# A change to a kernel

A Trainium2 kernel in raw Bass for eight cores. Each change is traced through the code before it is run; then its result is given, and at the end why.

## The inputs

From the reference program:

~~~python
kernel_name = 'mk_seq_postln_d1_jaxref_1024_752de4'
def setup_inputs(seed: int = 0):
    np.random.seed(seed)
    _w = jnp.asarray
    def _L0_attn_setup():
        import jax, jax.numpy as jnp
        import numpy as np
        D_MODEL = 1024
        B, S = (4, 4096)
        def _linear_scan(x_scan, a):
            def combine(l, r):
                al, xl = l
                ar, xr = r
                return (al * ar, ar * xl + xr)
            _, h = jax.lax.associative_scan(combine, (a, x_scan), axis=1)
            return h
        key = jax.random.key(seed)
        ks = jax.random.split(key, 4)
        scale = 1.0 / np.sqrt(D_MODEL)
        return {'x': jax.random.normal(ks[0], (B, S, D_MODEL), dtype=jnp.float32), 'Wg': jax.random.normal(ks[1], (D_MODEL, D_MODEL), dtype=jnp.float32) * scale, 'bg': jnp.zeros((D_MODEL,), dtype=jnp.float32), 'Wv': jax.random.normal(ks[2], (D_MODEL, D_MODEL), dtype=jnp.float32) * scale, 'bv': jnp.zeros((D_MODEL,), dtype=jnp.float32), 'Wd': jax.random.normal(ks[3], (D_MODEL, D_MODEL), dtype=jnp.float32) * scale, 'bd': jnp.ones((D_MODEL,), dtype=jnp.float32)}
    _L0_attn_in = _L0_attn_setup()
    def _L0_ffn_setup():
        import jax, jax.numpy as jnp
        import numpy as np
        DIM = 1024
        def _reference_tuple_inner(x, W_r, W_k, W_v, mu_r, mu_k):
            B, T, C = x.shape
            x_prev = jnp.concatenate([jnp.zeros((B, 1, C), x.dtype), x[:, :-1, :]], axis=1)
            xr = mu_r * x + (1.0 - mu_r) * x_prev
            xk = mu_k * x + (1.0 - mu_k) * x_prev
            r = jax.nn.sigmoid(jnp.einsum('btc,dc->btd', xr, W_r))
            k = jnp.einsum('btc,dc->btd', xk, W_k)
            k_act = jnp.square(jax.nn.relu(k))
            out = r * jnp.einsum('btc,dc->btd', k_act, W_v)
            new_state = x[:, -1, :]
            return (out, new_state)
        key = jax.random.key(seed)
        ks = jax.random.split(key, 6)
        B, T, C = (8, 2048, DIM)
        x = jax.random.normal(ks[0], (B, T, C), dtype=jnp.float32)
        s = 1.0 / np.sqrt(C)
        W_r = jax.random.uniform(ks[1], (C, C), jnp.float32, -s, s)
        W_k = jax.random.uniform(ks[2], (C, C), jnp.float32, -s, s)
        W_v = jax.random.uniform(ks[3], (C, C), jnp.float32, -s, s)
        mu_r = jax.random.uniform(ks[4], (C,), jnp.float32)
        mu_k = jax.random.uniform(ks[5], (C,), jnp.float32)
        return {'x': x, 'W_r': W_r, 'W_k': W_k, 'W_v': W_v, 'mu_r': mu_r, 'mu_k': mu_k}
    _L0_ffn_in = _L0_ffn_setup()
    _d = {
        "L0_attn_x": _L0_attn_in["x"],
        "L0_attn_Wg": _L0_attn_in["Wg"],
        "L0_attn_bg": _L0_attn_in["bg"],
        "L0_attn_Wv": _L0_attn_in["Wv"],
        "L0_attn_bv": _L0_attn_in["bv"],
        "L0_attn_Wd": _L0_attn_in["Wd"],
        "L0_attn_bd": _L0_attn_in["bd"],
        "L0_ffn_W_r": _L0_ffn_in["W_r"],
        "L0_ffn_W_k": _L0_ffn_in["W_k"],
        "L0_ffn_W_v": _L0_ffn_in["W_v"],
        "L0_ffn_mu_r": _L0_ffn_in["mu_r"],
        "L0_ffn_mu_k": _L0_ffn_in["mu_k"],
    }
    _x0 = _d["L0_attn_x"]
    _d["L0_attn_x"] = jax.random.normal(jax.random.fold_in(jax.random.key(seed), 1), (8, 4096, 1024), dtype=_x0.dtype)
    del _x0
    return _d
~~~

## The kernel

This version passes the check below. Parts that the changes do not touch are left out, as marked.

~~~python
import contextlib
import numpy as np
import concourse.bass as bass
import concourse.mybir as mybir
from concourse.bass_utils import run_bass_kernel_spmd
F32 = mybir.dt.float32
BF16 = mybir.dt.bfloat16
AF = mybir.ActivationFunctionType
ALU = mybir.AluOpType
D = 1024
NB = 8
T = 8
N = 512
SEQ = T * N
EPS = 1e-5
LAST = T - 1
H = N // 2
UNITS = [(t, k) for t in range(T) for k in range(NB)]
UIDX = {tk: u for u, tk in enumerate(UNITS)}
NU = len(UNITS)
NSLOT = NU + NB * T
END = NSLOT
STAT_AT = {t: 8 * t + 11 for t in range(T)}
STAT_AT.update({T + t: NU + 8 * t + (11 if t < T - 2 else 10) for t in range(T - 1)})
Q_STATS = {s: q for q, s in STAT_AT.items()}
Q_FIRST = {s + 1: q for q, s in STAT_AT.items()}
Q_SECOND = {s + 2: q for q, s in STAT_AT.items()}
Q_THIRD = {s + 3: q for q, s in STAT_AT.items()}
Q_FOURTH = {s + 4: q for q, s in STAT_AT.items()}
SUM_AT = {}
SQ_AT = {}
# ... lines 32 to 51 left out
MIX_AT = {}
# ... lines 53 to 56 left out
W_AT = {20 + 3 * i: (i // 4, i % 4) for i in range(12)}
ZUSE = {t: (t % 2, t // 2 + 1) for t in range(T)}
def build_nc():
    nc = bass.Bass("TRN2", target_bir_lowering=False)
    xt = nc.dram_tensor("xt", [T, 2, 128, 4 * N], F32, kind="ExternalInput").ap()
    wg_d = nc.dram_tensor("wg", [NB, 128, 1024], F32, kind="ExternalInput").ap()
    wv_d = nc.dram_tensor("wv", [NB, 128, 1024], F32, kind="ExternalInput").ap()
    wd_d = nc.dram_tensor("wd", [NB, 128, 1024], F32, kind="ExternalInput").ap()
    wr_d = nc.dram_tensor("wr", [NB, 128, 1024], F32, kind="ExternalInput").ap()
    wk_d = nc.dram_tensor("wk", [NB, 128, 1024], F32, kind="ExternalInput").ap()
    wo_d = nc.dram_tensor("wvf", [NB, 128, 1024], F32, kind="ExternalInput").ap()
    bpk_d = nc.dram_tensor("bpk", [128, 40], F32, kind="ExternalInput").ap()
    yt = nc.dram_tensor("yt", [T, 128, NB * N], F32, kind="ExternalOutput").ap()
    y1d = nc.dram_tensor("y1d", [128, NB * SEQ], F32, kind="Internal").ap()
    y1d3 = y1d.rearrange("p (k n) -> p k n", k=NB)
    es = contextlib.ExitStack()
    with es:
        def sb(name, shape, dt, stack=es):
            return stack.enter_context(nc.sbuf_tensor(name, shape, dt))
# ... lines 76 to 85 left out
        zs = sb("zs", [128, 4 * N], BF16)
        zq = sb("zq", [128, 4 * N], F32)
        acc = sb("acc", [128, 2 * N], F32)
        zqs = sb("zqs", [128, N], BF16)
        var = sb("var", [128, N], F32)
        bpk = sb("bpk_s", [128, 40], F32)
        ones = sb("ones", [128, 128], BF16)
        carry = sb("carry", [128, NB], F32)
        eps = sb("eps", [128, 1], F32)
        part_a = contextlib.ExitStack()
        wgb = sb("wgb", [128, 8192], BF16, part_a)
        wvb = sb("wvb", [128, 8192], BF16, part_a)
        wdb = sb("wdb", [128, 8192], BF16, part_a)
        xres = sb("xres", [128, 4 * N], F32, part_a)
        sg = sb("sg", [128, 2 * N], F32, part_a)
        aa = sb("aa", [128, 2 * N], F32, part_a)
        part_a.close()
        rb = [sb("r0", [128, NB * N], F32), sb("r1", [128, NB * N], F32)]
        kab = [sb("kab0", [128, NB * N], BF16), sb("kab1", [128, NB * N], BF16)]
# ... lines 105 to 107 left out
        bank = [es.enter_context(nc.psum_tensor(f"b{i}", [128, N], F32)) for i in range(6)]
        psm = es.enter_context(nc.psum_tensor("psm", [128, N], F32))
        psq = es.enter_context(nc.psum_tensor("psq", [128, N], F32))
        def sem(name):
            return es.enter_context(nc.semaphore(name))
# ... lines 113 to 121 left out
        s_yo = [[sem(f"y{i}_out{h}") for h in range(2)] for i in range(2)]
        s_trio, s_grp, s_stat = sem("trio"), sem("grp"), sem("stat")
        s_sg, s_tv, s_sd = sem("sg_done"), sem("tv_done"), sem("sd_done")
        s_msq, s_rs, s_zq = sem("msq"), sem("rs"), sem("zq_done")
        s_rl, s_kab, s_r = sem("rl_done"), sem("kab_done"), sem("r_done")
        s_xs, s_scan, s_var, s_sub, s_app = sem("xs"), sem("scan"), sem("var_done"), sem("sub"), sem("app")
        s_myk, s_myr, s_xk, s_xr, s_om = sem("muy_k"), sem("muy_r"), sem("xk_mix"), sem("xr_mix"), sem("om")
        s_aff, s_car, s_z, s_zs, s_res = sem("aff"), sem("car"), sem("z_add"), sem("zs_done"), sem("res_add")
        s_rend, s_zsv, s_end_st, s_end_sq = sem("res_end"), sem("zs_end"), sem("end_stat"), sem("end_msq")
        s_end_var, s_end_ln, s_end_rs = sem("end_var"), sem("end_ln"), sem("end_rs")
        s_end_sub, s_end_app, s_end_out = sem("end_sub"), sem("end_app"), sem("end_out")
        s_omu, s_zero = sem("omu"), sem("y1_zero")
        s_add1, s_add2, s_add3, s_zqs = sem("sq_add1"), sem("sq_add2"), sem("sq_add3"), sem("zqs_done")
        block = es.enter_context(nc.Block())
        zqb = zq[:, :].bitcast(BF16)
        xf = y1a[:, 0:NB * N]
        y1buf = [y1a, z0]
        xk = [xra, xbf[1]]
        xr = [xbf[0], xrb]
        xin = [xbf[0], xbf[1], xra]
        def blk(t, k):
            return t[:, k * N:(k + 1) * N]
        def ring(t, i, n):
            return t[:, (i % n) * N:(i % n + 1) * N]
        def zcols(q, lo, hi):
            if q >= T:
                return rb[(q - T) % 2][:, lo * N:hi * N]
            return (z0, z1)[ZUSE[q][0]][:, lo * N:hi * N]
        def z3(q, h):
            return zcols(q, 4 * h, 4 * h + 4).rearrange("p (k n) -> p k n", k=4)
        def y1now(t, k):
            return y1buf[t % 2][:, k * (N + 1) + 1:(k + 1) * (N + 1)]
        def half1(k, h):
            first = k * (N + 1) + 1 + h * H
            return y1buf[LAST % 2][:, first:first + H]
        def y1prev(t, k):
            return y1buf[t % 2][:, k * (N + 1):k * (N + 1) + N]
        rend = rb[LAST % 2]
        endv = var
        pm = (psm, bank[(24 * LAST + 32) % 6])
        pq = (psq, bank[(24 * LAST + 33) % 6])
        def cols(h):
            return slice(h * H, (h + 1) * H)
        def half(t, k, h):
            return t[:, k * N + h * H:k * N + (h + 1) * H]
        def halves(t, k, n, h):
            return t[:, k * N:(k + n) * N].rearrange("p (k n) -> p k n", k=n)[:, :, h * H:(h + 1) * H]
        def over4(t):
            return bass.AP(t, 0, [[N, 128], [0, 4], [1, H]])
        mean4 = bass.AP(psm, 0, [[N, 128], [0, 4], [1, N]])
        rstd4 = bass.AP(psq, 0, [[N, 128], [0, 4], [1, N]])
        def wt(w, k, kc):
            return w[:, (k * 8 + kc) * 128:(k * 8 + kc + 1) * 128]
        @block.sync
        def _(sp):
            for k in range(NB):
                sp.dma_start(out=blk(xf, k), in_=xt[0, k // 4][:, (k % 4) * N:(k % 4 + 1) * N]).then_inc(s_xf[k], 16)
            sp.dma_start(out=bpk[:, :], in_=bpk_d).then_inc(s_bpk, 16)
            def load_res(u):
                t, k = UNITS[u]
                sp.wait_ge(s_z, u - 3 if u >= 12 else u - 7)
                sp.dma_start(out=ring(xres, u, 4), in_=xt[t, k // 4][:, (k % 4) * N:(k % 4 + 1) * N]).then_inc(s_xres[u % 4], 16)
            def load_y1(t, k):
                b, n = ZUSE[t]
                sp.wait_ge(s_st[b][k // 4], 16 * n)
                if t == 0:
                    sp.wait_ge(s_zero, 1)
                    sp.dma_start(out=y1now(0, k), in_=y1d3[:, k, 0:N]).then_inc(s_y1[k], 16)
                    return
                b, n = ZUSE[t - 1]
                sp.wait_ge(s_st[b][k // 4], 16 * n)
                if t == 1:
                    sp.wait_ge(s_st[0][0], 16 * ZUSE[6][1])
                    sp.wait_ge(s_st[0][1], 16 * ZUSE[6][1])
                else:
                    sp.wait_ge(s_res, 8 * (t - 2) + k + 1)
                sp.dma_start(out=y1buf[t % 2][:, k * (N + 1):(k + 1) * (N + 1)],
                             in_=y1d3[:, k, t * N - 1:(t + 1) * N]).then_inc(s_y1[k], 16)
            def store(q, h):
                sp.wait_ge(s_app, 2 * q + h + 1)
                if q < T:
                    sp.dma_start(out=y1d3[:, 4 * h:4 * h + 4, q * N:(q + 1) * N],
                                 in_=z3(q, h)).then_inc(s_st[ZUSE[q][0]][h], 16)
                else:
                    sp.dma_start(out=yt[q - T][:, 4 * h * N:(4 * h + 4) * N],
                                 in_=zcols(q, 4 * h, 4 * h + 4)).then_inc(s_yo[(q - T) % 2][h], 16)
            for s in range(END):
                if 8 <= s + 3 < NU:
                    load_res(s + 3)
                if s in Q_THIRD:
                    store(Q_THIRD[s], 0)
                if s in Q_FOURTH:
                    store(Q_FOURTH[s], 1)
                if s == 44:
                    for k in range(NB):
                        load_y1(0, k)
                if s == NU - 1:
                    for k in range(NB):
                        load_y1(1, k)
                if s >= NU + 7:
                    t, j = (s - NU - 7) // 8 + 2, (s - NU - 7) % 8
                    if t < T and j < 3:
                        for k in ((0, 1), (2, 3, 4), (5, 6, 7))[j]:
                            load_y1(t, k)
            yl = yt[LAST].rearrange("p (k n) -> p k n", k=NB)
            for h in range(2):
                for j in range(2):
                    sp.wait_ge(s_end_app, 2 * h + j + 1)
                    sp.dma_start(out=yl[:, 4 * j:4 * j + 4, cols(h)],
                                 in_=halves(rend, 4 * j, 4, h)).then_inc(s_end_out, 16)
            for i in range(2):
                for h in range(2):
                    sp.wait_ge(s_yo[i][h], 16 * (T // 2 - i))
            sp.wait_ge(s_end_out, 64)
        @block.gpsimd
        def _(g):
            def load_x(t, h):
                if t >= 3:
                    last = UIDX[(t - 3, NB - 1)]
                    g.wait_ge(s_trio, 3 * last + 3)
                g.dma_start(out=xin[t % 3][:, 4 * h * N:(4 * h + 4) * N], in_=xt[t, h]).then_inc(s_xbf[t % 3], 16)
            def load_wa(k):
                cols = slice(k * 1024, (k + 1) * 1024)
                g.dma_start(out=wgb[:, cols], in_=wg_d[k]).then_inc(s_wa[k][0], 16)
                g.dma_start(out=wvb[:, cols], in_=wv_d[k]).then_inc(s_wa[k][1], 16)
                g.dma_start(out=wdb[:, cols], in_=wd_d[k]).then_inc(s_wa[k][2], 16)
            load_wa(0)
            g.wait_ge(s_xf[4], 16)
            for k in range(1, 4):
                load_wa(k)
            def affine(u):
                g.wait_ge(s_sd, u + 1)
                g.tensor_scalar(out=ring(aa, u, 2), in0=ring(aa, u, 2), scalar1=0.998, scalar2=0.001,
                                op0=ALU.mult, op1=ALU.add).then_inc(s_aff, 1)
            def z_add(u):
                t, k = UNITS[u]
                g.wait_ge(s_scan, u + 1)
                zb = zcols(t, k, k + 1)
                g.tensor_copy(out=carry[:, k:k + 1], in_=zb[:, N - 1:N]).then_inc(s_car, 1)
                g.wait_ge(s_car, u + 1)
                if t == 0:
                    residual = blk(xf, k)
                else:
                    g.wait_ge(s_xres[u % 4], 16 * (u // 4 - 1))
                    residual = ring(xres, u, 4)
                g.tensor_tensor(out=zb, in0=zb, in1=residual, op=ALU.add).then_inc(s_z, 1)
            def pair_sum(q, k):
                if q < T:
                    g.wait_ge(s_z, UIDX[(q, 4 + k)] + 1)
                else:
                    g.wait_ge(s_res, 8 * (q - T) + 4 + k + 1)
                if q >= 1:
                    g.wait_ge(s_stat, q)
                g.tensor_tensor(out=blk(zs, k), in0=zcols(q, k, k + 1), in1=zcols(q, 4 + k, 5 + k),
                                op=ALU.add).then_inc(s_zs, 1)
            def res_add(t, k):
                g.wait_ge(s_om, 8 * t + k + 1)
                zb = blk(rb[t % 2], k)
                g.tensor_tensor(out=zb, in0=zb, in1=y1now(t, k), op=ALU.add).then_inc(s_res, 1)
            for s in range(END):
                if s < NU:
# ... lines 283 to 298 left out
                if s == 12:
                    g.wait_ge(s_z, 8)
                    g.memset(bass.AP(y1a, 0, [[NB * (N + 1), 128], [N + 1, NB]]), 0.0).then_inc(s_zero, 1)
                if s in W_AT:
                    of, c = W_AT[s]
                    cols_c = slice(c * 2048, (c + 1) * 2048)
                    if of == 0:
                        g.dma_start(out=wrb[:, cols_c].rearrange("p (k n) -> p k n", k=2), in_=wr_d[2 * c:2 * c + 2].rearrange("k p n -> p k n")).then_inc(s_wr, 16)
                    elif of == 1:
                        g.dma_start(out=wob[:, cols_c].rearrange("p (k n) -> p k n", k=2), in_=wo_d[2 * c:2 * c + 2].rearrange("k p n -> p k n")).then_inc(s_wo, 16)
                    else:
                        g.dma_start(out=wkb[:, cols_c].rearrange("p (k n) -> p k n", k=2), in_=wk_d[2 * c:2 * c + 2].rearrange("k p n -> p k n")).then_inc(s_wk, 16)
            def res_half(j):
                h, k = j // 8, j % 8
                g.wait_ge(s_om, 8 * LAST + j + 1)
                zb = half(rend, k, h)
                g.tensor_tensor(out=zb, in0=zb, in1=half1(k, h), op=ALU.add).then_inc(s_res, 1)
            def pair_half(h, k):
                g.wait_ge(s_res, 8 * LAST + 8 * h + 4 + k + 1)
                g.tensor_tensor(out=half(zs, k, h), in0=half(rend, k, h), in1=half(rend, 4 + k, h),
                                op=ALU.add).then_inc(s_zs, 1)
            for h in range(2):
                for k in range(NB - h):
                    res_half(8 * h + k)
                    if h == 1 and 4 <= k < 6:
                        pair_half(h, k - 4)
        @block.scalar
        def _(a):
            a.wait_ge(s_bpk, 16)
            a.wait_ge(s_const, 4)
            def evac(u):
                t, k = UNITS[u]
                b = 3 * (u % 2)
                if u >= 2:
                    a.wait_ge(s_scan, u - 1)
                a.wait_ge(s_trio, 3 * u + 1)
# ... lines 335 to 342 left out
            def square(q, p):
                if q < T:
                    a.wait_ge(s_z, UIDX[(q, 2 * p + 1)] + 1)
                else:
                    a.wait_ge(s_res, 8 * (q - T) + 2 * p + 2)
                if p >= 2:
                    a.wait_ge(s_add1, q + 1)
                elif q >= 1:
                    a.wait_ge(s_zqs, q)
                a.activation(out=zq[:, (p % 2) * 2 * N:(p % 2 + 1) * 2 * N], in_=zcols(q, 2 * p, 2 * p + 2),
                             func=AF.Square).then_inc(s_zq, 1)
            def square_mean(q):
                a.wait_ge(s_stat, q + 1)
                a.activation(out=var[:, :], in_=psm[:, :], func=AF.Square).then_inc(s_msq, 1)
            def rstd(q):
                a.wait_ge(s_var, q + 1)
                a.activation(out=var[:, :], in_=var[:, :], func=AF.Ln, bias=eps[:, 0:1]).then_inc(s_msq, 1)
                a.wait_ge(s_msq, 2 * q + 2)
                a.activation(out=psq[:, :], in_=var[:, :], func=AF.Exp, scale=-0.5).then_inc(s_rs, 1)
            def relu(n):
                t, k = n // 8, n % 8
                gidx = 24 * t + k
                a.wait_ge(s_grp, gidx + 1)
                if n >= 2:
                    a.wait_ge(s_kab, n - 1)
                else:
                    a.wait_ge(s_scan, NU)
                a.activation(out=ring(rl, n, 2), in_=bank[gidx % 6][:, :], func=AF.Relu).then_inc(s_rl, 1)
            def relu_square(n):
                t, k = n // 8, n % 8
                a.wait_ge(s_rl, n + 1)
                if t >= 2:
                    a.wait_ge(s_grp, 24 * (t - 2) + 24)
                a.activation(out=blk(kab[t % 2], k), in_=ring(rl, n, 2), func=AF.Square).then_inc(s_kab, 1)
            def gate(n):
                t, k = n // 8, n % 8
                gidx = 24 * t + 8 + k
                a.wait_ge(s_grp, gidx + 1)
                if t >= 2:
                    a.wait_ge(s_yo[t % 2][k // 4], 16 * (t // 2))
                a.activation(out=blk(rb[t % 2], k), in_=bank[gidx % 6][:, :], func=AF.Sigmoid).then_inc(s_r, 1)
            def muy_k(t, k):
                a.wait_ge(s_y1[k], 16 * (t + 1))
                if t == 1 and k < 2:
                    a.wait_ge(s_xr, 8)
                elif 8 * t + k >= 2:
                    a.wait_ge(s_xk, 8 * t + k - 1)
                a.activation(out=ring(muy, k, 2), in_=y1now(t, k), func=AF.Copy,
                             scale=bpk[:, 32 + k:33 + k]).then_inc(s_myk, 1)
            def muy_r(t, k):
                a.wait_ge(s_y1[k], 16 * (t + 1))
                if t == 0 and k < 2:
                    a.wait_ge(s_xk, 8)
                elif t == 1 and k < 2:
                    a.wait_ge(s_scan, NU)
                else:
                    a.wait_ge(s_xr, 8 * t + k - 1)
                a.activation(out=ring(muy2 if t else muy, k, 2), in_=y1now(t, k), func=AF.Copy,
                             scale=bpk[:, 24 + k:25 + k]).then_inc(s_myr, 1)
            for s in range(END):
                if s in Q_FIRST:
# ... lines 404 to 419 left out
                if NU - 15 <= s < NU - 7:
                    muy_k(0, s - NU + 15)
                if NU - 7 <= s < NU + 1:
                    muy_r(0, s - NU + 7)
                for t, k in MIX_AT.get(s, ()):
                    muy_k(t, k)
                    muy_r(t, k)
                if s in Q_FIRST:
                    rstd(Q_FIRST[s])
            def square_half(h, k, n, added, count):
                a.wait_ge(added, count)
                if h == 0 and k == 0:
                    a.wait_ge(s_stat, 2 * T - 1)
                a.activation(out=halves(zqb, k, n, h), in_=halves(rend, k, n, h), func=AF.Square).then_inc(s_zq, 1)
            def statistics(h):
                a.wait_ge(s_end_st, h + 1)
                a.activation(out=endv[:, cols(h)], in_=pm[h][:, 0:H], func=AF.Square).then_inc(s_end_sq, 1)
                a.wait_ge(s_end_var, h + 1)
                a.activation(out=endv[:, cols(h)], in_=endv[:, cols(h)], func=AF.Ln,
                             bias=eps[:, 0:1]).then_inc(s_end_ln, 1)
                a.wait_ge(s_end_ln, h + 1)
                a.activation(out=pq[h][:, 0:H], in_=endv[:, cols(h)], func=AF.Exp,
                             scale=-0.5).then_inc(s_end_rs, 1)
            for k in range(0, NB, 2):
                square_half(0, k, 2, s_res, 8 * LAST + k + 2)
            statistics(0)
            for k in range(0, 6, 2):
                square_half(1, k, 2, s_res, 8 * LAST + 8 + k + 2)
            square_half(1, 6, 1, s_res, 8 * LAST + 8 + 7)
            square_half(1, 7, 1, s_rend, 1)
            statistics(1)
        @block.vector
        def _(v):
            v.memset(ones[:, :], 1.0 / D).then_inc(s_const, 1)
            v.memset(zs[:, 0:N], 0.0).then_inc(s_const, 1)
            v.memset(carry[:, :], 0.0).then_inc(s_const, 1)
            v.memset(eps[:, :], EPS).then_inc(s_const, 1)
            for k in range(NB):
                v.wait_ge(s_xf[k], 16)
                v.tensor_copy(out=blk(xbf[0], k), in_=blk(xf, k)).then_inc(s_xc, 1)
            v.wait_ge(s_bpk, 16)
            v.wait_ge(s_const, 4)
            v.tensor_scalar(out=omu[:, :], in0=bpk[:, 24:40], scalar1=-1.0, scalar2=1.0,
                            op0=ALU.mult, op1=ALU.add).then_inc(s_omu, 1)
            v.wait_ge(s_omu, 1)
            def product(u):
                b = 3 * (u % 2)
                v.wait_ge(s_sg, u + 1)
                v.wait_ge(s_tv, u + 1)
                v.tensor_tensor(out=ring(sg, u, 2), in0=ring(sg, u, 2), in1=bank[b + 1][:, :],
                                op=ALU.mult).then_inc(s_xs, 1)
            def scan(u):
                t, k = UNITS[u]
                v.wait_ge(s_aff, u + 1)
                v.wait_ge(s_xs, u + 1)
                if t >= 1:
                    v.wait_ge(s_car, UIDX[(t - 1, k)] + 1)
                b, n = ZUSE[t]
                if n >= 2:
                    v.wait_ge(s_st[b][k // 4], 16 * (n - 1))
                v.tensor_tensor_scan(out=zcols(t, k, k + 1), data0=ring(aa, u, 2), data1=ring(sg, u, 2),
                                     initial=carry[:, k:k + 1], op0=ALU.mult, op1=ALU.add).then_inc(s_scan, 1)
            def variance(q):
                v.wait_ge(s_msq, 2 * q + 1)
                v.tensor_tensor(out=var[:, :], in0=psq[:, :], in1=var[:, :],
                                op=ALU.subtract).then_inc(s_var, 1)
            def centre(q, h):
                v.wait_ge(s_zs, 4 * q + 4)
                v.wait_ge(s_zq, 4 * q + 4)
                v.tensor_tensor(out=z3(q, h), in0=z3(q, h), in1=mean4, op=ALU.subtract).then_inc(s_sub, 1)
            def scale(q, h):
                v.wait_ge(s_rs, q + 1)
                v.wait_ge(s_sub, 2 * q + h + 1)
                v.tensor_tensor(out=z3(q, h), in0=z3(q, h), in1=rstd4, op=ALU.mult).then_inc(s_app, 1)
            def add_first(q):
                v.wait_ge(s_zq, 4 * q + 2)
                v.tensor_tensor(out=acc[:, :], in0=zq[:, 0:2 * N], in1=zq[:, 2 * N:4 * N],
                                op=ALU.add).then_inc(s_add1, 1)
            def add_second(q):
                v.wait_ge(s_zq, 4 * q + 4)
                v.tensor_tensor(out=zq[:, 0:2 * N], in0=zq[:, 0:2 * N], in1=zq[:, 2 * N:4 * N],
                                op=ALU.add).then_inc(s_add2, 1)
            def add_third(q):
                v.wait_ge(s_add2, q + 1)
                v.tensor_tensor(out=acc[:, :], in0=acc[:, :], in1=zq[:, 0:2 * N], op=ALU.add).then_inc(s_add3, 1)
                v.wait_ge(s_add3, q + 1)
                if q >= 1:
                    v.wait_ge(s_stat, q)
                v.tensor_tensor(out=zqs[:, :], in0=acc[:, 0:N], in1=acc[:, N:2 * N],
                                op=ALU.add).then_inc(s_zqs, 1)
            def mix_k(t, k):
                v.wait_ge(s_myk, 8 * t + k + 1)
                if t == 0:
                    v.wait_ge(s_zero, 1)
                if t < 2:
                    v.wait_ge(s_trio, 3 * UIDX[((5, 7)[t], NB - 1)] + 3)
                else:
                    v.wait_ge(s_grp, 24 * (t - 2) + 8)
                v.scalar_tensor_tensor(out=blk(xk[t % 2], k), in0=y1prev(t, k), scalar=omu[:, 8 + k:9 + k],
                                       in1=ring(muy, k, 2), op0=ALU.mult, op1=ALU.add).then_inc(s_xk, 1)
            def mix_r(t, k):
                v.wait_ge(s_myr, 8 * t + k + 1)
                if t == 0:
                    v.wait_ge(s_trio, 3 * UIDX[(6, NB - 1)] + 3)
                elif t == 1:
                    v.wait_ge(s_z, NU)
                else:
                    v.wait_ge(s_grp, 24 * (t - 2) + 16)
                v.scalar_tensor_tensor(out=blk(xr[t % 2], k), in0=y1prev(t, k), scalar=omu[:, k:k + 1],
                                       in1=ring(muy2 if t else muy, k, 2), op0=ALU.mult,
                                       op1=ALU.add).then_inc(s_xr, 1)
            def gated(t, k):
                gidx = 24 * t + 16 + k
                v.wait_ge(s_r, 8 * t + k + 1)
                v.wait_ge(s_grp, gidx + 1)
                zb = blk(rb[t % 2], k)
                v.tensor_tensor(out=zb, in0=zb, in1=bank[gidx % 6][:, :], op=ALU.mult).then_inc(s_om, 1)
            for s in range(END):
                if s in ADD1_AT and s < NU + 8:
# ... lines 539 to 569 left out
                if NU - 7 <= s < NU + 1:
                    mix_r(0, s - NU + 7)
                for t, k in MIX_AT.get(s, ()):
                    mix_k(t, k)
                    mix_r(t, k)
            def gated_half(j):
                h, k = j // 8, j % 8
                v.wait_ge(s_r, 8 * LAST + k + 1)
                v.wait_ge(s_grp, 24 * LAST + 16 + j + 1)
                zb = half(rend, k, h)
                v.tensor_tensor(out=zb, in0=zb, in1=bank[(24 * LAST + 16 + j) % 6][:, 0:H],
                                op=ALU.mult).then_inc(s_om, 1)
            def variance_half(h):
                v.wait_ge(s_end_sq, h + 1)
                v.tensor_tensor(out=endv[:, cols(h)], in0=pq[h][:, 0:H], in1=endv[:, cols(h)],
                                op=ALU.subtract).then_inc(s_end_var, 1)
            def centre_half(h, j):
                zb = halves(rend, 4 * j, 4, h)
                v.tensor_tensor(out=zb, in0=zb, in1=over4(pm[h]), op=ALU.subtract).then_inc(s_end_sub, 1)
            def scale_half(h, j):
                v.wait_ge(s_end_rs, h + 1)
                v.wait_ge(s_end_sub, 2 * h + j + 1)
                zb = halves(rend, 4 * j, 4, h)
                v.tensor_tensor(out=zb, in0=zb, in1=over4(pq[h]), op=ALU.mult).then_inc(s_end_app, 1)
            def pair_first(k):
                v.wait_ge(s_res, 8 * LAST + 4 + k + 1)
                if k == 0:
                    v.wait_ge(s_stat, 2 * T - 1)
                v.tensor_tensor(out=half(zs, k, 0), in0=half(rend, k, 0), in1=half(rend, 4 + k, 0),
                                op=ALU.add).then_inc(s_zsv, 1)
            for j in range(6):
                gated_half(j)
            for j in range(6, 10):
                gated_half(j)
                pair_first(j - 6)
            gated_half(10)
            variance_half(0)
            gated_half(11)
            centre_half(0, 0)
            gated_half(12)
            centre_half(0, 1)
            gated_half(13)
            scale_half(0, 0)
            gated_half(14)
            gated_half(15)
            v.wait_ge(s_om, 8 * LAST + 16)
            v.tensor_tensor(out=half(rend, 7, 1), in0=half(rend, 7, 1), in1=half1(7, 1),
                            op=ALU.add).then_inc(s_rend, 1)
            v.wait_ge(s_res, 8 * LAST + 15)
            v.tensor_tensor(out=half(zs, 2, 1), in0=half(rend, 2, 1), in1=half(rend, 6, 1),
                            op=ALU.add).then_inc(s_zsv, 1)
            v.wait_ge(s_rend, 1)
            v.tensor_tensor(out=half(zs, 3, 1), in0=half(rend, 3, 1), in1=half(rend, 7, 1),
                            op=ALU.add).then_inc(s_zsv, 1)
            scale_half(0, 1)
            variance_half(1)
            centre_half(1, 0)
            centre_half(1, 1)
            scale_half(1, 0)
            scale_half(1, 1)
        @block.tensor
        def _(p):
            p.wait_ge(s_const, 4)
            for _ in range(36):
                p.matmul(out=psm[:, :], lhsT=ones[:, :], rhs=zs[:, 0:N], start=True, stop=True)
            def trio(u):
                t, k = UNITS[u]
                b = 3 * (u % 2)
                if u == 0:
# ... lines 639 to 659 left out
            def group(t, i):
# ... lines 661 to 663 left out
                if old < 0:
                    u = NU - 2 + gidx // 3
                    p.wait_ge((s_sg, s_xs, s_sd)[gidx % 3], u + 1)
                else:
                    p.wait_ge((s_rl, s_r, s_om)[old % 24 // 8], 8 * (old // 24) + old % 8 + 1)
                w = (wkb, wrb, wob)[kind]
                rhs = (xk[t % 2], xr[t % 2], kab[t % 2])[kind]
# ... lines 671 to 682 left out
            def stats(q):
                if q >= 1:
                    p.wait_ge(s_app, 2 * q)
                for k in range(4):
                    p.wait_ge(s_zs, 4 * q + k + 1)
                    p.matmul(out=psm[:, :], lhsT=ones[:, :], rhs=blk(zs, k), start=(k == 0), stop=(k == 3))
                p.wait_ge(s_zqs, q + 1)
                p.matmul(out=psq[:, :], lhsT=ones[:, :], rhs=zqs[:, :], start=True, stop=True).then_inc(s_stat, 1)
            for s in range(END):
# ... lines 692 to 700 left out
            def out_half(j):
                h, k = j // 8, j % 8
                gidx = 24 * LAST + 16 + j
                if j < 6:
                    p.wait_ge(s_r, 8 * LAST + j + 3)
                else:
                    p.wait_ge(s_om, 8 * LAST + j - 5)
                for kc in range(NB):
                    if j == 0:
                        p.wait_ge(s_kab, 8 * LAST + kc + 1)
                    mm = p.matmul(out=bank[gidx % 6][:, 0:H], lhsT=wt(wob, k, kc), rhs=half(kab[LAST % 2], kc, h),
                                  start=(kc == 0), stop=(kc == NB - 1))
                mm.then_inc(s_grp, 1)
            def stat_half(h):
                if h == 0:
                    p.wait_ge(s_app, 2 * (2 * T - 1))
                else:
                    p.wait_ge(s_om, 8 * LAST + 12)
                sums = 4 * (2 * T - 1)
                for k in range(NB - 2 * h):
                    p.wait_ge(s_zq, sums + 4 * h + k // 2 + 1)
                    p.matmul(out=pq[h][:, 0:H], lhsT=ones[:, :], rhs=half(zqb, k, h), start=(k == 0),
                             stop=(k == NB - 1))
                for k in range(4):
                    if h == 0:
                        p.wait_ge(s_zsv, k + 1)
                    elif k < 2:
                        p.wait_ge(s_zs, sums + k + 1)
                    else:
                        p.wait_ge(s_zsv, 4 + k - 1)
                    mm = p.matmul(out=pm[h][:, 0:H], lhsT=ones[:, :], rhs=half(zs, k, h), start=(k == 0),
                                  stop=(k == 3))
                for k in range(NB - 2 * h, NB):
                    p.wait_ge(s_zq, sums + 4 + k - 2)
                    mm = p.matmul(out=pq[h][:, 0:H], lhsT=ones[:, :], rhs=half(zqb, k, h), start=False,
                                  stop=(k == NB - 1))
                mm.then_inc(s_end_st, 1)
            for j in range(11):
                out_half(j)
# ... lines 740 to 744 left out
def slab_lin(w):
    return np.ascontiguousarray(
        np.asarray(w, np.float32).reshape(8, 128, 8, 128)
        .transpose(2, 1, 0, 3).reshape(NB, 128, 1024))
def kernel(L0_attn_x, L0_attn_Wg, L0_attn_bg, L0_attn_Wv, L0_attn_bv, L0_attn_Wd,
           L0_attn_bd, L0_ffn_W_r, L0_ffn_W_k, L0_ffn_W_v, L0_ffn_mu_r, L0_ffn_mu_k):
    x = np.asarray(L0_attn_x, dtype=np.float32)
    B = x.shape[0]
# ... lines 753 to 765 left out
    in_maps = []
    for b in range(B):
        m = dict(shared)
        m["xt"] = np.ascontiguousarray(
            x[b].reshape(T, N, 2, 4, 128).transpose(0, 2, 4, 3, 1)).reshape(T, 2, 128, 4 * N)
        in_maps.append(m)
    res = run_bass_kernel_spmd(nc, in_maps, core_ids=list(range(B)))
    out = np.empty((B, SEQ, D), dtype=np.float32)
    for b in range(B):
        out[b] = np.asarray(res.results[b]["yt"]).reshape(T, 128, NB, N).transpose(0, 3, 2, 1).reshape(SEQ, D)
    return out
~~~

## The check

Each version is built for the chip and then run in the instruction-level simulator with its race detector on. The run must end, and the outputs must be finite and agree with the reference within bounds. A version can fail by a data race, a semaphore race, a deadlock, NaN or inf, wrong values, a read of memory that it has not written, or a refusal by the build. The simulator fills memory that was never written with NaN and refuses most reads of bytes that still belong to an earlier tile.

## Change 1, to the kernel above

~~~diff
--- before.py
+++ after.py
@@ -92,6 +92,7 @@
         ones = sb("ones", [128, 128], BF16)
         carry = sb("carry", [128, NB], F32)
         eps = sb("eps", [128, 1], F32)
+        warm = sb("warm", [128, 1], F32)
         part_a = contextlib.ExitStack()
         wgb = sb("wgb", [128, 8192], BF16, part_a)
         wvb = sb("wvb", [128, 8192], BF16, part_a)
@@ -130,6 +131,8 @@
         s_rend, s_zsv, s_end_st, s_end_sq = sem("res_end"), sem("zs_end"), sem("end_stat"), sem("end_msq")
         s_end_var, s_end_ln, s_end_rs = sem("end_var"), sem("end_ln"), sem("end_rs")
         s_end_sub, s_end_app, s_end_out = sem("end_sub"), sem("end_app"), sem("end_out")
+        s_end_mc, s_end_rc = sem("end_mean_copy"), sem("end_rs_copy")
+        s_end_subg, s_end_appg, s_end_outg = sem("end_sub_g"), sem("end_app_g"), sem("end_out_g")
         s_omu, s_zero = sem("omu"), sem("y1_zero")
         s_add1, s_add2, s_add3, s_zqs = sem("sq_add1"), sem("sq_add2"), sem("sq_add3"), sem("zqs_done")
         block = es.enter_context(nc.Block())
@@ -166,8 +169,14 @@
             return t[:, k * N + h * H:k * N + (h + 1) * H]
         def halves(t, k, n, h):
             return t[:, k * N:(k + n) * N].rearrange("p (k n) -> p k n", k=n)[:, :, h * H:(h + 1) * H]
-        def over4(t):
-            return bass.AP(t, 0, [[N, 128], [0, 4], [1, H]])
+        def rhalf(k, n, h):
+            return rend[:, h * 4 * N + k * H:h * 4 * N + (k + n) * H]
+        def rblocks(k, n, h):
+            return rhalf(k, n, h).rearrange("p (k n) -> p k n", k=n)
+        def over(t, n):
+            return bass.AP(t, 0, [[N, 128], [0, n], [1, H]])
+        def over_acc(first, n):
+            return bass.AP(acc, first, [[2 * N, 128], [0, n], [1, H]])
         mean4 = bass.AP(psm, 0, [[N, 128], [0, 4], [1, N]])
         rstd4 = bass.AP(psq, 0, [[N, 128], [0, 4], [1, N]])
         def wt(w, k, kc):
@@ -223,16 +232,21 @@
                     if t < T and j < 3:
                         for k in ((0, 1), (2, 3, 4), (5, 6, 7))[j]:
                             load_y1(t, k)
-            yl = yt[LAST].rearrange("p (k n) -> p k n", k=NB)
-            for h in range(2):
-                for j in range(2):
-                    sp.wait_ge(s_end_app, 2 * h + j + 1)
-                    sp.dma_start(out=yl[:, 4 * j:4 * j + 4, cols(h)],
-                                 in_=halves(rend, 4 * j, 4, h)).then_inc(s_end_out, 16)
+            def store_end(h, lo, hi, count):
+                first = h * 4 * N + lo * H
+                sp.wait_ge(s_end_app, count)
+                sp.dma_start(out=yt[LAST][:, first:first + (hi - lo) * H],
+                             in_=rhalf(lo, hi - lo, h)).then_inc(s_end_out, 16)
+            store_end(0, 0, 2, 1)
+            store_end(0, 2, 4, 2)
+            store_end(0, 4, 6, 3)
+            store_end(1, 0, 2, 4)
+            store_end(1, 2, 5, 5)
             for i in range(2):
                 for h in range(2):
                     sp.wait_ge(s_yo[i][h], 16 * (T // 2 - i))
-            sp.wait_ge(s_end_out, 64)
+            sp.wait_ge(s_end_out, 5 * 16)
+            sp.wait_ge(s_end_outg, 2 * 16)
         @block.gpsimd
         def _(g):
             def load_x(t, h):
@@ -311,17 +325,28 @@
             def res_half(j):
                 h, k = j // 8, j % 8
                 g.wait_ge(s_om, 8 * LAST + j + 1)
-                zb = half(rend, k, h)
-                g.tensor_tensor(out=zb, in0=zb, in1=half1(k, h), op=ALU.add).then_inc(s_res, 1)
+                g.tensor_tensor(out=rhalf(k, 1, h), in0=rhalf(k, 1, h), in1=half1(k, h),
+                                op=ALU.add).then_inc(s_res, 1)
             def pair_half(h, k):
                 g.wait_ge(s_res, 8 * LAST + 8 * h + 4 + k + 1)
-                g.tensor_tensor(out=half(zs, k, h), in0=half(rend, k, h), in1=half(rend, 4 + k, h),
+                g.tensor_tensor(out=half(zs, k, h), in0=rhalf(k, 1, h), in1=rhalf(4 + k, 1, h),
                                 op=ALU.add).then_inc(s_zs, 1)
+            def apply_pool(h, lo, n):
+                g.wait_ge(s_end_st, h + 1)
+                g.wait_ge(s_end_mc, h + 1)
+                g.tensor_tensor(out=rblocks(lo, n, h), in0=rblocks(lo, n, h), in1=over_acc(h * H, n),
+                                op=ALU.subtract).then_inc(s_end_subg, 1)
+                g.wait_ge(s_end_rc, h + 1)
+                g.wait_ge(s_end_subg, h + 1)
+                g.tensor_tensor(out=rblocks(lo, n, h), in0=rblocks(lo, n, h), in1=over_acc(N + h * H, n),
+                                op=ALU.mult).then_inc(s_end_appg, 1)
             for h in range(2):
                 for k in range(NB - h):
                     res_half(8 * h + k)
-                    if h == 1 and 4 <= k < 6:
+                    if h == 1 and 4 <= k:
                         pair_half(h, k - 4)
+            apply_pool(0, 6, 2)
+            apply_pool(1, 5, 3)
         @block.scalar
         def _(a):
             a.wait_ge(s_bpk, 16)
@@ -378,6 +403,13 @@
                 t, k = n // 8, n % 8
                 gidx = 24 * t + 8 + k
                 a.wait_ge(s_grp, gidx + 1)
+                if t == LAST:
+                    a.wait_ge(s_yo[t % 2][0], 16 * (t // 2))
+                    a.wait_ge(s_yo[t % 2][1], 16 * (t // 2))
+                    a.activation(out=rend[:, :].rearrange("p (h k n) -> p h k n", h=2, k=NB)[:, :, k, :],
+                                 in_=bank[gidx % 6][:, :].rearrange("p (h n) -> p h n", h=2),
+                                 func=AF.Sigmoid).then_inc(s_r, 1)
+                    return
                 if t >= 2:
                     a.wait_ge(s_yo[t % 2][k // 4], 16 * (t // 2))
                 a.activation(out=blk(rb[t % 2], k), in_=bank[gidx % 6][:, :], func=AF.Sigmoid).then_inc(s_r, 1)
@@ -426,20 +458,26 @@
                     muy_r(t, k)
                 if s in Q_FIRST:
                     rstd(Q_FIRST[s])
+            a.activation(out=warm[:, :], in_=eps[:, :], func=AF.Ln)
             def square_half(h, k, n, added, count):
                 a.wait_ge(added, count)
                 if h == 0 and k == 0:
                     a.wait_ge(s_stat, 2 * T - 1)
-                a.activation(out=halves(zqb, k, n, h), in_=halves(rend, k, n, h), func=AF.Square).then_inc(s_zq, 1)
+                a.activation(out=halves(zqb, k, n, h), in_=rblocks(k, n, h), func=AF.Square).then_inc(s_zq, 1)
             def statistics(h):
                 a.wait_ge(s_end_st, h + 1)
                 a.activation(out=endv[:, cols(h)], in_=pm[h][:, 0:H], func=AF.Square).then_inc(s_end_sq, 1)
+                if h == 0:
+                    a.wait_ge(s_zqs, 2 * T - 1)
+                a.activation(out=acc[:, h * H:(h + 1) * H], in_=pm[h][:, 0:H], func=AF.Copy).then_inc(s_end_mc, 1)
                 a.wait_ge(s_end_var, h + 1)
                 a.activation(out=endv[:, cols(h)], in_=endv[:, cols(h)], func=AF.Ln,
                              bias=eps[:, 0:1]).then_inc(s_end_ln, 1)
                 a.wait_ge(s_end_ln, h + 1)
                 a.activation(out=pq[h][:, 0:H], in_=endv[:, cols(h)], func=AF.Exp,
                              scale=-0.5).then_inc(s_end_rs, 1)
+                a.activation(out=acc[:, N + h * H:N + (h + 1) * H], in_=endv[:, cols(h)], func=AF.Exp,
+                             scale=-0.5).then_inc(s_end_rc, 1)
             for k in range(0, NB, 2):
                 square_half(0, k, 2, s_res, 8 * LAST + k + 2)
             statistics(0)
@@ -448,6 +486,10 @@
             square_half(1, 6, 1, s_res, 8 * LAST + 8 + 7)
             square_half(1, 7, 1, s_rend, 1)
             statistics(1)
+            for h, lo in ((0, 6), (1, 5)):
+                a.wait_ge(s_end_appg, h + 1)
+                a.dma_start(out=yt[LAST][:, h * 4 * N + lo * H:(h + 1) * 4 * N],
+                            in_=rhalf(lo, NB - lo, h)).then_inc(s_end_outg, 16)
         @block.vector
         def _(v):
             v.memset(ones[:, :], 1.0 / D).then_inc(s_const, 1)
@@ -576,26 +618,26 @@
                 h, k = j // 8, j % 8
                 v.wait_ge(s_r, 8 * LAST + k + 1)
                 v.wait_ge(s_grp, 24 * LAST + 16 + j + 1)
-                zb = half(rend, k, h)
-                v.tensor_tensor(out=zb, in0=zb, in1=bank[(24 * LAST + 16 + j) % 6][:, 0:H],
+                v.tensor_tensor(out=rhalf(k, 1, h), in0=rhalf(k, 1, h), in1=bank[(24 * LAST + 16 + j) % 6][:, 0:H],
                                 op=ALU.mult).then_inc(s_om, 1)
             def variance_half(h):
                 v.wait_ge(s_end_sq, h + 1)
                 v.tensor_tensor(out=endv[:, cols(h)], in0=pq[h][:, 0:H], in1=endv[:, cols(h)],
                                 op=ALU.subtract).then_inc(s_end_var, 1)
-            def centre_half(h, j):
-                zb = halves(rend, 4 * j, 4, h)
-                v.tensor_tensor(out=zb, in0=zb, in1=over4(pm[h]), op=ALU.subtract).then_inc(s_end_sub, 1)
-            def scale_half(h, j):
+            def centre_half(h, lo, n):
+                v.wait_ge(s_end_mc, h + 1)
+                v.tensor_tensor(out=rblocks(lo, n, h), in0=rblocks(lo, n, h), in1=over(pm[h], n),
+                                op=ALU.subtract).then_inc(s_end_sub, 1)
+            def scale_half(h, lo, n, count):
                 v.wait_ge(s_end_rs, h + 1)
-                v.wait_ge(s_end_sub, 2 * h + j + 1)
-                zb = halves(rend, 4 * j, 4, h)
-                v.tensor_tensor(out=zb, in0=zb, in1=over4(pq[h]), op=ALU.mult).then_inc(s_end_app, 1)
+                v.wait_ge(s_end_sub, count)
+                v.tensor_tensor(out=rblocks(lo, n, h), in0=rblocks(lo, n, h), in1=over(pq[h], n),
+                                op=ALU.mult).then_inc(s_end_app, 1)
             def pair_first(k):
                 v.wait_ge(s_res, 8 * LAST + 4 + k + 1)
                 if k == 0:
                     v.wait_ge(s_stat, 2 * T - 1)
-                v.tensor_tensor(out=half(zs, k, 0), in0=half(rend, k, 0), in1=half(rend, 4 + k, 0),
+                v.tensor_tensor(out=half(zs, k, 0), in0=rhalf(k, 1, 0), in1=rhalf(4 + k, 1, 0),
                                 op=ALU.add).then_inc(s_zsv, 1)
             for j in range(6):
                 gated_half(j)
@@ -605,28 +647,27 @@
             gated_half(10)
             variance_half(0)
             gated_half(11)
-            centre_half(0, 0)
+            centre_half(0, 0, 2)
             gated_half(12)
-            centre_half(0, 1)
+            centre_half(0, 2, 2)
             gated_half(13)
-            scale_half(0, 0)
+            scale_half(0, 0, 2, 1)
             gated_half(14)
             gated_half(15)
             v.wait_ge(s_om, 8 * LAST + 16)
-            v.tensor_tensor(out=half(rend, 7, 1), in0=half(rend, 7, 1), in1=half1(7, 1),
+            v.tensor_tensor(out=rhalf(7, 1, 1), in0=rhalf(7, 1, 1), in1=half1(7, 1),
                             op=ALU.add).then_inc(s_rend, 1)
-            v.wait_ge(s_res, 8 * LAST + 15)
-            v.tensor_tensor(out=half(zs, 2, 1), in0=half(rend, 2, 1), in1=half(rend, 6, 1),
+            v.wait_ge(s_rend, 1)
+            v.tensor_tensor(out=half(zs, 3, 1), in0=rhalf(3, 1, 1), in1=rhalf(7, 1, 1),
                             op=ALU.add).then_inc(s_zsv, 1)
-            v.wait_ge(s_rend, 1)
-            v.tensor_tensor(out=half(zs, 3, 1), in0=half(rend, 3, 1), in1=half(rend, 7, 1),
-                            op=ALU.add).then_inc(s_zsv, 1)
-            scale_half(0, 1)
+            scale_half(0, 2, 2, 2)
             variance_half(1)
-            centre_half(1, 0)
-            centre_half(1, 1)
-            scale_half(1, 0)
-            scale_half(1, 1)
+            centre_half(1, 0, 2)
+            centre_half(0, 4, 2)
+            centre_half(1, 2, 3)
+            scale_half(0, 4, 2, 4)
+            scale_half(1, 0, 2, 3)
+            scale_half(1, 2, 3, 5)
         @block.tensor
         def _(p):
             p.wait_ge(s_const, 4)
@@ -724,10 +765,10 @@
                 for k in range(4):
                     if h == 0:
                         p.wait_ge(s_zsv, k + 1)
-                    elif k < 2:
+                    elif k < 3:
                         p.wait_ge(s_zs, sums + k + 1)
                     else:
-                        p.wait_ge(s_zsv, 4 + k - 1)
+                        p.wait_ge(s_zsv, 5)
                     mm = p.matmul(out=pm[h][:, 0:H], lhsT=ones[:, :], rhs=half(zs, k, h), start=(k == 0),
                                   stop=(k == 3))
                 for k in range(NB - 2 * h, NB):
@@ -772,5 +813,7 @@
     res = run_bass_kernel_spmd(nc, in_maps, core_ids=list(range(B)))
     out = np.empty((B, SEQ, D), dtype=np.float32)
     for b in range(B):
-        out[b] = np.asarray(res.results[b]["yt"]).reshape(T, 128, NB, N).transpose(0, 3, 2, 1).reshape(SEQ, D)
+        y = np.asarray(res.results[b]["yt"])
+        out[b, :LAST * N] = y[:LAST].reshape(LAST, 128, NB, N).transpose(0, 3, 2, 1).reshape(LAST * N, D)
+        out[b, LAST * N:] = y[LAST].reshape(128, 2, NB, H).transpose(1, 3, 2, 0).reshape(N, D)
     return out
~~~

### Trace

1. The hunks in order.
 - `warm` [128,1] is allocated (4 bytes per partition).
 - Five semaphores are added: `s_end_mc`, `s_end_rc`, `s_end_subg`, `s_end_appg`, `s_end_outg`.
 - `rhalf`, `rblocks`, `over` and `over_acc` are added; `rend` is laid out half-major.
 - Sync: five `store_end` calls replace four strided stores, and the final counts change.
 - Pool: `res_half` and `pair_half` use `rhalf`, `pair_half` also runs for k=6, and `apply_pool` runs twice.
 - Scalar: `gate` gets a LAST form, a `warm` Ln is added, means and rstd are copied into `acc`, and two DMAs are issued.
 - Vector: helpers are re-addressed, `wait_ge(s_res, 8 * LAST + 15)` and the `zs` block 2 sum are removed, and the tail is reordered.
 - Tensor: the `s_zs`/`s_zsv` waits of `stat_half(1)` change.
 - Host: the last tile is unpacked separately.

2. Layout. `rhalf(k,1,h)` starts at column h·2048 + k·256. For (0,0) that is 0:256, for (3,1) 2816:3072, for (7,1) 3840:4096, and the tile has 4096 columns. The LAST form of `gate` views `rend` as (h=2, k=8, n=256), so block k half h lands at h·2048 + k·256, which agrees. Bank columns split as (h, n=256), also in agreement. The host reshapes `y[LAST]` to (128, 2, 8, 256) and transposes to (h, n, k, p), giving row h·256+n and feature k·128+p. The layout is consistent.

3. Does `gate` at t=7 overwrite bytes still being stored from tile 5? Block 0 now touches columns 0:256 and 2048:2304, the latter in store half 1. The code waits for both `s_yo[1][0]` and `s_yo[1][1]` at 16·3=48, the three stores of tiles 1, 3 and 5. Each is the full count for a DMA, and each store follows the `s_app` of its tile. Closed. The tile 5 stores are issued at sync steps 118 and 119 (`STAT_AT[13]` = 64+40+11 = 115), behind `load_y1` calls that need only tile 5 residuals. Nothing printed there makes a cycle.

4. `acc` reuse. `statistics(0)` waits `s_zqs >= 15`. The last `add_third`, q=14, raises it to 15 with the instruction that reads `acc`. Means go to columns 0:256 and 256:512, rstd to 512:768 and 768:1024. `over_acc(h*H, n)` and `over_acc(N + h*H, n)` read those, with row step 1024. Pool waits `s_end_mc` and `s_end_rc` at h+1 before each. All Pool operands are SBUF, as the Trainium skill requires in its PSUM page. `warm` reads `eps` after the scalar queue's `s_const >= 4`.

5. PSUM banks. `pm[1]` is bank 200 % 6 = 2 and `pq[1]` bank 201 % 6 = 3. Can the scalar copy of `pm[h]` meet the vector read in `centre_half`? That function waits `s_end_mc >= h+1`. `variance_half` may overlap the copy, but it reads `pq[h]`, another bank. The second Exp reads `endv` and writes `acc`, both SBUF. No collision.

6. Tail counts. Centre order is (0,0), (0,2), (1,0), (0,4), (1,2), giving `s_end_sub` 1 to 5. The scales wait 1, 2, 4, 3, 5, each the number of its own centre. `s_end_app` rises 1 to 5 for (0,0), (0,2), (0,4), (1,0), (1,2), which are the counts `store_end` uses. Five stores give 80 and two give 32. Pool applies blocks 6,7 of half 0 and 5,6,7 of half 1, so the coverage is complete and disjoint.

7. Does `apply_pool` overwrite blocks that others still read? It waits `s_end_st >= h+1`. That is raised after matmuls that waited for every square (`s_zq`) and every pair sum (`s_zsv`, `s_zs`) of the half. All readers are therefore finished.

8. The half 1 pair sums. `pair_half(1,2)` at k=6 waits `s_res >= 56+8+4+2+1 = 71`, reached by `res_half(14)`. Before the tail `s_zs` is 60, and the three sums make 61 to 63. PE waits 61, 62, 63 for k=0,1,2, then `s_zsv >= 5`, which is four `pair_first` plus the block 3 sum. No count is missing.

9. The removed vector wait. The old tail held `v.wait_ge(s_res, 8 * LAST + 15)`, that is 71, ahead of the block 2 sum and therefore also ahead of the block 3 sum. The new tail reads `rhalf(3, 1, 1)` and `rhalf(7, 1, 1)` after only `v.wait_ge(s_rend, 1)`. `s_rend` covers block 7, which Vector itself finished. Who writes block 3 of half 1 last? Pool's `res_half(11)`: it waits `s_om >= 68`, adds `half1(3, 1)` in place to columns 2816:3072, and raises `s_res` to 68.

10. Does another wait carry that order to Vector?
 - `pair_first` waits `s_res` at most 56+4+3+1 = 64, which is half 0 only.
 - `gated_half(12)` to `(15)` wait `s_r` and `s_grp`. The printed `out_half(j)` waits `s_om >= 56+j-5`, at most 66, and never `s_res`.
 - `s_end_sq`, `s_end_mc` and `s_end_rs` at 1 come from `statistics(0)`, which scalar issues before `square_half(1, ...)`. Its last `s_res` wait is 64.
 - `s_om >= 72` is Vector's own count. It lets Pool start but says nothing of Pool's finish.

11. Could the unprinted tensor lines 740 to 744 supply the order? They hold the remaining calls. `stat_half(1)` waits `s_zsv >= 5`, raised by the very sum in question, and it feeds only `s_end_st`. If it preceded `out_half(15)` the chain would close on itself, since `gated_half(15)` comes before that sum. `stat_half(0)` waits on half 0 squares and sums. So no increment Vector waits on, as printed, lies behind `s_res >= 68`.

12. The consequence. Pool's read-modify-write of columns 2816:3072 and Vector's read of the same columns have no ordering path. Vector has several instructions between `gated_half(11)` and the sum, so Pool may usually be done in time and the numbers may even be right. That is timing, not an order. The architecture page of the Trainium skill says the engines run in parallel and synchronise only through semaphores.

13. Weighing. The layout, `acc`, the banks, the counts and the stores all close. One fault is left: the block 3 pair sum of half 1 lost the `s_res` wait that guarded Pool's residual add. A race detector that follows semaphore order should report this SBUF pair. Wrong values would need Pool to be late as well. The forecast is a data race between `res_half(11)` and the Vector sum into `half(zs, 3, 1)`.

Verdict before the run: it fails with a data race (chance of passing: 8 in 100).

### Result

The version failed with a data race.

~~~text
RaceCondition: Single-core race (core 0)
READ(r1) without proper synchronization with prior op WRITE(r1) which is Pool instruction #375, but this READ is only synchronized with Pool instructions through #371.
Prior Instruction I-1315 :  PL TensorTensor out=[dt.float32@r1_set+2816:[[4096, 128], [1, 256]]] in=[dt.float32@r1_set+2816:[[4096, 128], [1, 256]], dt.float32@z0_set+1796:[[4104, 128], [1, 256]]] op=AluOpType.add  update:S[res_add]++1
Current Instruction I-4520 : DVE TensorTensor out=[dt.bfloat16@zs_set+1792:[[2048, 128], [1, 256]]] in=[dt.float32@r1_set+2816:[[4096, 128], [1, 256]], dt.float32@r1_set+3840:[[4096, 128], [1, 256]]] op=AluOpType.add  update:S[zs_end]++1
~~~

## Trying a fix

Step 9 found it. Pool #375, the write of `r1_set+2816`, is `res_half(11)`. Instruction I-4520 reads that range into `zs_set+1792`. Vector is ordered only through #371, `res_half(7)`, count 64; the sum needs `s_res` at `8 * LAST + 12`, or 68.

~~~diff
--- before.py
+++ after.py
@@ -658,4 +658,5 @@
             v.tensor_tensor(out=rhalf(7, 1, 1), in0=rhalf(7, 1, 1), in1=half1(7, 1),
                             op=ALU.add).then_inc(s_rend, 1)
+            v.wait_ge(s_res, 8 * LAST + 12)
             v.wait_ge(s_rend, 1)
             v.tensor_tensor(out=half(zs, 3, 1), in0=rhalf(3, 1, 1), in1=rhalf(7, 1, 1),
~~~

`res_half(11)` raises `s_res` to 68 with its own write, so the sum then follows it. Pool reaches that add after `s_om >= 68`, which `gated_half(11)` has already supplied, and `apply_pool` comes later in Pool's queue, so no cycle appears. Block 7 stays covered by `s_rend`. The later half 1 centre and scale calls sit behind `s_end_mc >= 2`. The remaining risk is a second race that the first report hid. Chance of passing: 92 in 100.

The patched version passed the check.

The pass confirms that one wait ends the reported race and that no second failure shows in the simulator; the patched version was not run on a chip. It cures the fault with the count of the add itself, 68. Vector gives up the freedom to start the sum before Pool's add, which was the fault; the wait also holds the instructions behind the sum in Vector's queue. Block 2's sum stays on Pool, and no other printed place needs the same mend.

## Why change 1 failed

The deciding rule is the one in the Trainium skill's architecture page: engines run in parallel and synchronise only through semaphores. The block 3 sum was protected by `v.wait_ge(s_res, 8 * LAST + 15)`, which stood before the block 2 sum on the same queue and covered both. A chip would be exposed too: Vector could read block 3 before its residual is added, giving wrong statistics.

The trace in hindsight. The forecast was right, and by the true cause. Steps 9 and 10 decided it.

Step 3 is false in "need only tile 5 residuals": `load_y1(7, k)` also waits `s_st[1][k//4]` and `s_st[0][k//4]` at 16·4 = 64 each. Its conclusion on the stores stands, since the patched version ended.

Step 11 reasoned about the left-out tensor lines; the message settles that they gave no order past #371. The pass of the patched version supports, in the simulator, the conclusions of steps 2 to 8 on layout, `acc`, banks and counts, though no run tested those hunks alone.

To carry over. When a wait leaves a queue, as here with a sum that moved to another engine, check every later access on that queue that relied on the wait, operand by operand: here `s_rend` covered block 7 but not block 3.
